# A change to a kernel

A Trainium2 kernel in Tile for eight cores. Each change is traced through the code before it is run; then its result is given, and at the end why.

## The inputs

From the reference program:

~~~python
kernel_name = 'mk_vit_tower_d1_tok_img768_r4_a7be16'
~~~

The reference program's inputs, by name, type and shape, before any split over the cores:

~~~text
x: bfloat16 [64, 3, 224, 224]
L0_tok_ln1_g: bfloat16 [768]
L0_tok_ln1_b: bfloat16 [768]
L0_tok_W: bfloat16 [768, 192]
L0_tok_b: bfloat16 [192]
L0_tok_ln2_g: bfloat16 [192]
L0_tok_ln2_b: bfloat16 [192]
L0_attn_w_qkv: bfloat16 [576, 192]
L0_attn_b_qkv: bfloat16 [576]
L0_attn_w_proj: bfloat16 [192, 192]
L0_attn_b_proj: bfloat16 [192]
L0_ffn_ln1_g: bfloat16 [192]
L0_ffn_ln1_b: bfloat16 [192]
L0_ffn_in_w: bfloat16 [576, 192]
L0_ffn_in_b: bfloat16 [576]
L0_ffn_out_w: bfloat16 [192, 192]
L0_ffn_out_b: bfloat16 [192]
L0_ffn_mlp_w1: bfloat16 [192, 768]
L0_ffn_mlp_b1: bfloat16 [768]
L0_ffn_mlp_w2: bfloat16 [768, 192]
L0_ffn_mlp_b2: bfloat16 [192]
L0_ffn_ln2_g: bfloat16 [192]
L0_ffn_ln2_b: bfloat16 [192]
L0_ffn_gate_w: bfloat16 [4, 192]
L0_ffn_gate_b: bfloat16 [4]
L0_ffn_exp_w1: bfloat16 [4, 192, 768]
L0_ffn_exp_b1: bfloat16 [4, 768]
L0_ffn_exp_w2: bfloat16 [4, 768, 192]
L0_ffn_exp_b2: bfloat16 [4, 192]
~~~

## The kernel

This version passes the check below.

~~~python
import concourse.bass as bass
from concourse import mybir
from concourse.masks import make_identity
F32 = mybir.dt.float32
BF = mybir.dt.bfloat16
ALU = mybir.AluOpType
ACTF = mybir.ActivationFunctionType
NG = 2
NT = 7
P = 112
D = 192
GC = NT * P
EPS = 1e-5
def input_shard_spec():
    return {"x": (("core_a", "core_b", "hbm"), None, None, None)}
class Kern:
    def __init__(self, tc, ins, outs):
        self.tc, self.nc, self.ins, self.out = tc, tc.nc, ins, outs[0]
    def tile(self, shape, dt, name):
        return self.const.tile(shape, dt, name=name)
    def mm(self, shape, dt, name):
        return self.pmm.tile(shape, dt, name=name, tag="mm")
    def load_x(self, g):
        nc = self.nc
        X = self.xp.tile([56, 3, 16, 224], BF, name=f"X{g}", tag="X")
        for b in range(4):
            src = self.ins["x"][4 * g + b].rearrange("c (h q) w -> h c (q w)", q=16)
            (nc.sync if b % 2 == 0 else nc.scalar).dma_start(out=X[14 * b:14 * b + 14].rearrange("h c q w -> h c (q w)"), in_=src)
        return X
    def row_bcast(self, name, n=P):
        t = self.tile([n, D], BF, name=f"bc_{name}")
        self.nc.gpsimd.dma_start(out=t[:], in_=self.ins[name][None, :].to_broadcast([n, D]))
        return t
    def setup(self):
        nc, ins = self.nc, self.ins
        self.ident = self.tile([128, 128], BF, "ident")
        make_identity(nc, self.ident[:])
        self.ones = self.tile([128, 128], BF, "ones")
        nc.vector.memset(self.ones[:], 1.0)
        self.mhalf = self.tile([P, NT], F32, "mhalf")
        nc.vector.memset(self.mhalf[:], -0.5)
        self.tri = self.tile([P, NT, 4, 4], F32, "tri")
        nc.vector.memset(self.tri[:], 0.0)
        for e in range(1, 4):
            nc.vector.memset(self.tri[:, :, e, 0:e], 1.0)
        wtg = self.hp.tile([128, 2, 6, D], BF, name="wtg", tag="hT")
        wt, wg = wtg[:, 0], wtg[:, 1]
        nc.sync.dma_start(out=wt.rearrange("r (ph c) e -> r ph c e", ph=2),
                          in_=ins["L0_tok_W"][:, :].rearrange("(ph r c) e -> r ph c e", ph=2, c=3))
        g1 = self.tile([128, 6], BF, "g1")
        b1 = self.tile([128, 6], BF, "b1")
        for t, n in ((g1, "L0_tok_ln1_g"), (b1, "L0_tok_ln1_b")):
            nc.gpsimd.dma_start(out=t[:].rearrange("r (ph c) -> r ph c", ph=2),
                                in_=ins[n][:].rearrange("(ph r c) -> r ph c", ph=2, c=3))
        nc.vector.tensor_tensor(out=wg, in0=wt, in1=g1[:].unsqueeze(2).to_broadcast([128, 6, D]), op=ALU.mult)
        b1bc = self.tmp.tile([128, 6, P], BF, name="b1bc")
        nc.vector.tensor_copy(out=b1bc[:], in_=b1[:].unsqueeze(2).to_broadcast([128, 6, P]))
        ps = self.mm([128, 2, D], F32, "ps_c")
        for i in range(6):
            nc.tensor.matmul(ps[:, 0, :], lhsT=self.ones[:], rhs=wg[:, i, :], start=i == 0, stop=i == 5)
        for i in range(6):
            nc.tensor.matmul(ps[:P, 1, :], lhsT=b1bc[:, i, :], rhs=wt[:, i, :], start=i == 0, stop=i == 5)
        cs = self.tmp.tile([128, D], F32, name="cs")
        nc.scalar.mul(cs[:], ps[:, 0, :], 1.0 / 768)
        self.wc = self.tile([128, 6, D + 1], BF, "wc")
        nc.vector.tensor_tensor(out=self.wc[:, :, 0:D], in0=wg, in1=cs[:].unsqueeze(1).to_broadcast([128, 6, D]), op=ALU.subtract)
        nc.vector.memset(self.wc[:, :, D:D + 1], 1.0)
        tb = self.row_bcast("L0_tok_b")
        self.cbc = self.tile([P, D], F32, "cbc")
        nc.vector.tensor_tensor(out=self.cbc[:], in0=ps[:P, 1, :], in1=tb[:], op=ALU.add)
        self.g2 = self.row_bcast("L0_tok_ln2_g")
        self.b2 = self.row_bcast("L0_tok_ln2_b")
    def setup_attn(self, l):
        nc, ins = self.nc, self.ins
        wq, bq, wp, bp = (("L0_attn_w_qkv", "L0_attn_b_qkv", "L0_attn_w_proj", "L0_attn_b_proj") if l == 1 else
                          ("L0_ffn_in_w", "L0_ffn_in_b", "L0_ffn_out_w", "L0_ffn_out_b"))
        nat = self.tmp.tile([96, 6, D], BF, name=f"nat{l}", tag="nat")
        nc.sync.dma_start(out=nat[:], in_=ins[wq][:, :].rearrange("(a r) k -> r a k", r=96))
        natp = self.tmp.tile([96, 2, D], BF, name=f"natp{l}", tag="natp")
        nc.sync.dma_start(out=natp[:], in_=ins[wp][:, :].rearrange("(a r) k -> r a k", r=96))
        wqk = self.tile([97, 2, 2, 12, 32], BF, f"wqk{l}")
        wv = self.tile([97, 2, 12, 16], BF, f"wv{l}")
        nc.gpsimd.memset(wqk[:], 0.0)
        order = "k (d h) -> k h d" if l == 1 else "k (h d) -> k h d"
        for kk in range(2):
            ps = self.mm([96, 576], BF, "ps_w")
            for a in range(6):
                nc.tensor.transpose(ps[:, a * 96:(a + 1) * 96], nat[:, a, kk * 96:(kk + 1) * 96], self.ident[:96, :96])
            for s in range(3):
                src = ps[:, s * D:(s + 1) * D].rearrange(order, h=12)
                dst = wv[:96, kk] if s == 2 else wqk[:96, kk, s, :, 0:16]
                nc.vector.tensor_copy(out=dst, in_=src)
        bt = self.tmp.tile([97, 576], BF, name=f"bt{l}", tag="bt")
        nc.gpsimd.dma_start(out=bt[96:97, :], in_=ins[bq][None, :])
        for s in range(3):
            src = bt[96:97, s * D:(s + 1) * D].rearrange(order, h=12)
            dst = wv[96:97, 1] if s == 2 else wqk[96:97, 1, s, :, 0:16]
            nc.vector.tensor_copy(out=dst, in_=src)
        nc.vector.memset(wqk[96:97, 1, 1, :, 16:17], 1.0)
        wpt = self.tile([97, 2, D], BF, f"wpt{l}")
        ps = self.mm([96, 2, D], BF, "ps_wp")
        for kk in range(2):
            for o in range(2):
                nc.tensor.transpose(ps[:, kk, o * 96:(o + 1) * 96], natp[:, o, kk * 96:(kk + 1) * 96], self.ident[:96, :96])
        nc.vector.tensor_copy(out=wpt[:96], in_=ps[:])
        nc.gpsimd.dma_start(out=wpt[96:97, 1, :], in_=ins[bp][None, :])
        return wqk, wv, wpt
    def setup_ffn(self):
        nc, ins = self.nc, self.ins
        w1 = self.tile([97, 2, 5, 768], BF, "w1")
        w2 = self.tile([128, 5, 6, D], BF, "w2")
        for kk in range(2):
            nc.sync.dma_start(out=w1[:96, kk, 4, :], in_=ins["L0_ffn_mlp_w1"][kk * 96:(kk + 1) * 96, :])
            nc.sync.dma_start(out=w1[:96, kk, 0:4, :], in_=ins["L0_ffn_exp_w1"][:, kk * 96:(kk + 1) * 96, :].rearrange("e k h -> k e h"))
        nc.gpsimd.dma_start(out=w1[96:97, 1, 4, :], in_=ins["L0_ffn_mlp_b1"][None, :])
        nc.gpsimd.dma_start(out=w1[96:97, 1, 0:4, :], in_=ins["L0_ffn_exp_b1"][:, :][None, :, :])
        nc.sync.dma_start(out=w2[:, 4], in_=ins["L0_ffn_mlp_w2"][:, :].rearrange("(m r) e -> r m e", r=128))
        for e in range(4):
            nc.sync.dma_start(out=w2[:, e], in_=ins["L0_ffn_exp_w2"][e].rearrange("(m r) e -> r m e", r=128))
        self.w1, self.w2 = w1, w2
        gn = self.tile([4, D], BF, "gn")
        nc.gpsimd.dma_start(out=gn[:], in_=ins["L0_ffn_gate_w"][:, :])
        self.gw = self.tile([97, 2, 4], BF, "gw")
        ps = self.mm([96, 2, 4], BF, "ps_g")
        for kk in range(2):
            nc.tensor.transpose(ps[:, kk, :], gn[:, kk * 96:(kk + 1) * 96], self.ident[:4, :4])
        nc.vector.tensor_copy(out=self.gw[:96], in_=ps[:])
        nc.gpsimd.dma_start(out=self.gw[96:97, 1, :], in_=ins["L0_ffn_gate_b"][None, :])
        self.eb2 = self.tile([4, D], BF, "eb2")
        nc.gpsimd.dma_start(out=self.eb2[:], in_=ins["L0_ffn_exp_b2"][:, :])
        self.mb2 = self.row_bcast("L0_ffn_mlp_b2")
        self.aff = {}
        for k in (1, 2):
            g = self.tile([96, 2, 2], BF, f"aff{k}")
            nc.gpsimd.dma_start(out=g[:, 0, :], in_=ins[f"L0_ffn_ln{k}_g"][:].rearrange("(a r) -> r a", r=96))
            nc.gpsimd.dma_start(out=g[:, 1, :], in_=ins[f"L0_ffn_ln{k}_b"][:].rearrange("(a r) -> r a", r=96))
            gf = self.tile([96, 2, 2], F32, f"afff{k}")
            nc.vector.tensor_copy(out=gf[:], in_=g[:])
            self.aff[k] = gf
    def rsqrt(self, out, var, eps):
        nc = self.nc
        nc.gpsimd.tensor_scalar(out=out, in0=var, scalar1=eps, scalar2=None, op0=ALU.add)
        nc.gpsimd.tensor_tensor(out=out, in0=out, in1=self.mhalf[:], op=ALU.pow)
    def stats(self, src, name):
        nc = self.nc
        st = self.work.tile([P, NT, 6], F32, name=f"st_{name}", tag="st")
        mv = self.work.tile([P, NT, 2], F32, name=f"mv_{name}", tag="mv")
        for t in range(NT):
            nc.vector.bn_stats(out=st[:, t, :], in_=src[:, t, :])
            nc.vector.bn_aggr(out=mv[:, t, :], in_=st[:, t, :])
        return mv
    def apply(self, dst, src, mean, rstd):
        for t in range(NT):
            self.nc.vector.tensor_scalar(out=dst[:, t, :], in0=src[:, t, :], scalar1=mean[:, t:t + 1] if not isinstance(mean, bass.AP) else mean[:, t:t + 1],
                                         scalar2=rstd[:, t:t + 1], op0=ALU.subtract, op1=ALU.mult)
    def flip(self, src, name, aff=None, img=False):
        nc = self.nc
        xT = self.xt.tile([97, 2, GC], BF, name=f"xT_{name}", tag="xT")
        nc.gpsimd.memset(xT[96:97, 1, :], 1.0)
        for kk in range(2):
            ps = self.mm([96, GC], BF, f"psT_{name}")
            for t in range(NT):
                nc.tensor.transpose(ps[:, t * P:(t + 1) * P], src[:, t, kk * 96:(kk + 1) * 96], self.ident[:P, :P])
            dst, sp = xT[:96, kk, :], ps[:]
            if img:
                dst = dst.rearrange("k (b u h) -> k u b h", b=4, h=14)
                sp = sp.rearrange("k (u b h) -> k u b h", b=4, h=14)
            if aff is None:
                nc.vector.tensor_copy(out=dst, in_=sp)
            else:
                nc.vector.tensor_scalar(out=dst, in0=sp, scalar1=aff[:, 0, kk:kk + 1], scalar2=aff[:, 1, kk:kk + 1],
                                        op0=ALU.mult, op1=ALU.add)
        return xT
    def tok(self, g):
        nc = self.nc
        X = self.load_x(g)
        yr = self.big.tile([P, NT, D + 2], F32, name=f"yr{g}", tag="b1")
        for t in range(NT):
            ps = self.mm([128, 6, P], BF, "psX")
            for wh in range(2):
                w = 7 * wh + t
                xs = self.work.tile([56, 768], BF, name="xs", tag="xs", bufs=4)
                nc.vector.tensor_copy(out=xs[:].rearrange("p (a w) -> p a w", w=16), in_=X[:, :, :, w * 16:(w + 1) * 16].rearrange("p c q w -> p (c q) w"))
                for ph in range(2):
                    for c in range(3):
                        nc.tensor.transpose(ps[:, ph * 3 + c, 56 * wh:56 * wh + 56], xs[:, c * 256 + ph * 128:c * 256 + (ph + 1) * 128], self.ident[:56, :56])
            xk = self.work.tile([128, 6, P], BF, name="xk", tag="xk")
            nc.vector.tensor_copy(out=xk[:], in_=ps[:])
            sq = self.work.tile([128, 6, P], BF, name="sq", tag="sq")
            nc.scalar.activation(out=sq[:], in_=ps[:], func=ACTF.Square)
            py = self.mm([P, D + 2], F32, "py")
            for i in range(6):
                nc.tensor.matmul(py[:, 0:D + 1], lhsT=xk[:, i, :], rhs=self.wc[:, i, :], start=i == 0, stop=i == 5)
            for i in range(6):
                nc.tensor.matmul(py[:, D + 1:D + 2], lhsT=sq[:, i, :], rhs=self.ones[:, 0:1], start=i == 0, stop=i == 5)
            nc.scalar.copy(yr[:, t, :], py[:])
        m = self.work.tile([P, NT], F32, name=f"m{g}", tag="m")
        rs = self.work.tile([P, NT], F32, name=f"rs{g}", tag="rs")
        nc.vector.tensor_scalar(out=m[:], in0=yr[:, :, D], scalar1=1.0 / 768, scalar2=None, op0=ALU.mult)
        nc.vector.tensor_tensor(out=m[:], in0=m[:], in1=m[:], op=ALU.mult)
        nc.vector.scalar_tensor_tensor(out=rs[:], in0=yr[:, :, D + 1], scalar=1.0 / 768, in1=m[:], op0=ALU.mult, op1=ALU.subtract)
        self.rsqrt(rs[:], rs[:], EPS)
        y = yr[:, :, 0:D]
        for t in range(NT):
            nc.vector.scalar_tensor_tensor(out=y[:, t, :], in0=yr[:, t, 0:D], scalar=rs[:, t:t + 1], in1=self.cbc[:], op0=ALU.mult, op1=ALU.add)
        mv = self.stats(y, f"y{g}")
        rs2 = self.work.tile([P, NT], F32, name=f"rs2{g}", tag="rs")
        self.rsqrt(rs2[:], mv[:, :, 1], EPS)
        z = y
        self.apply(z, y, mv[:, :, 0], rs2)
        h0 = self.tile([P, NT, D], BF, f"h0_{g}")
        nc.gpsimd.tensor_tensor(out=z, in0=z, in1=self.g2[:].unsqueeze(1).to_broadcast([P, NT, D]), op=ALU.mult)
        nc.gpsimd.tensor_tensor(out=h0[:], in0=z, in1=self.b2[:].unsqueeze(1).to_broadcast([P, NT, D]), op=ALU.add)
        return h0
    def attn(self, l, g, xT, W):
        nc = self.nc
        wqk, wv, wpt = W
        qk = [self.qkp.tile([128, 3, 4, 196], BF, name=f"qk{l}{g}{s}", tag=f"qk{s}") for s in range(2)]
        for s in range(2):
            for j in range(3):
                for ip in range(2):
                    ps = self.mm([128, 392], F32, "psqk")
                    for kk in range(2):
                        nc.tensor.matmul(ps[:], lhsT=wqk[:96 + kk, kk, s].rearrange("k h d -> k (h d)")[:, j * 128:(j + 1) * 128],
                                         rhs=xT[:96 + kk, kk, ip * 392:(ip + 1) * 392], start=kk == 0, stop=kk == 1)
                    nc.vector.tensor_copy(out=qk[s][:, j, 2 * ip:2 * ip + 2, :].rearrange("p b c -> p (b c)"), in_=ps[:])
        v = self.qkp.tile([P, 4, 2, 12, 17], BF, name=f"v{l}{g}", tag="v")
        nc.gpsimd.memset(v[:, :, :, :, 16:17], 1.0)
        for b in range(4):
            ps = self.mm([P, 2, D], F32, "psv")
            for ch in range(2):
                for kk in range(2):
                    lhs = xT[:96 + kk, kk, b * 196 + 84 * ch:b * 196 + 84 * ch + P]
                    nc.tensor.matmul(ps[:, ch, :], lhsT=lhs, rhs=wv[:96 + kk, kk].rearrange("k h d -> k (h d)"), start=kk == 0, stop=kk == 1)
            nc.vector.tensor_copy(out=v[:, b, :, :, 0:16], in_=ps[:].rearrange("p c (h d) -> p c h d", d=16))
        aT = self.qkp.tile([97, 2, NT * 2, 56], BF, name=f"aT{l}{g}", tag="aT")
        nc.gpsimd.memset(aT[96:97, 1], 1.0)
        q, k = qk
        for b in range(4):
            po = self.ppo.tile([128, 2, 12, 17], F32, name="po", tag="po")
            for j in range(3):
                for hp in range(2):
                    S = self.psS.tile([P, 2, 512], F32, name="S", tag="S")
                    for i in range(2):
                        r = 32 * (2 * hp + i)
                        for ch in range(2):
                            nc.tensor.matmul(S[:, i, ch * 196:(ch + 1) * 196], lhsT=k[r:r + 32, j, b, 84 * ch:84 * ch + 112],
                                             rhs=q[r:r + 32, j, b, :], start=True, stop=True, tile_position=(r, 0))
                    pt = self.pp.tile([P, 2, 392], BF, name="pt", tag="pt")
                    nc.scalar.activation(out=pt[:], in_=S[:, :, 0:392], func=ACTF.Exp, scale=0.25)
                    for i in range(2):
                        h = 4 * j + 2 * hp + i
                        for qc in range(2):
                            for ch in range(2):
                                kn = 84 if ch == 0 else P
                                c0 = ch * 196 + 68 * qc
                                nc.tensor.matmul(po[:, qc, h, :], lhsT=pt[:kn, i, c0:c0 + 128], rhs=v[:kn, b, ch, h, :],
                                                 start=ch == 0, stop=ch == 1, skip_group_check=True)
            rec = self.work.tile([128, 2, 12, 1], F32, name="rec", tag="rec")
            nc.vector.reciprocal(out=rec[:], in_=po[:, :, :, 16:17])
            at = self.work.tile([128, 2, 12, 16], BF, name="at", tag="at")
            nc.vector.tensor_tensor(out=at[:], in0=po[:, :, :, 0:16], in1=rec[:].to_broadcast([128, 2, 12, 16]), op=ALU.mult)
            pt = self.mm([96, 2, 2, 128], BF, "pat")
            for kk in range(2):
                for qc in range(2):
                    nc.tensor.transpose(pt[:, kk, qc, :], at[:, qc].rearrange("p h d -> p (h d)")[:, kk * 96:(kk + 1) * 96], self.ident[:])
            for qc, (u0, u1, c0) in enumerate(((0, 9, 0), (9, 14, 58))):
                nc.vector.tensor_copy(out=aT[:96, :, u0:u1, b * 14:(b + 1) * 14],
                                      in_=pt[:, :, qc, c0:c0 + 14 * (u1 - u0)].rearrange("k a (u h) -> k a u h", h=14))
        def proj(ps, t):
            for kk in range(2):
                nc.tensor.matmul(ps, lhsT=aT[:96 + kk, kk, 2 * t:2 * t + 2, :].rearrange("k u p -> k (u p)"), rhs=wpt[:96 + kk, kk, :], start=kk == 0, stop=kk == 1)
        return proj
    def add_proj(self, proj, res, out):
        for t0 in range(0, NT, 2):
            n = min(2, NT - t0)
            ps = self.mm([P, 2, D], F32, "psp")
            for i in range(n):
                proj(ps[:, i, :], t0 + i)
            self.nc.vector.tensor_tensor(out=out[:, t0:t0 + n, :], in0=ps[:, 0:n, :], in1=res[:, t0:t0 + n, :], op=ALU.add)
    def expert(self, e, xT, t0, n):
        nc = self.nc
        hT = self.hp.tile([128, 6, 4 * P], BF, name="hT", tag="hT")
        N = n * P
        for mp in range(3):
            S = self.psS.tile([128, 2, 512], F32, name="S", tag="S")
            for i in range(2):
                m = 2 * mp + i
                for kk in range(2):
                    nc.tensor.matmul(S[:, i, 0:N], lhsT=self.w1[:96 + kk, kk, e, m * 128:(m + 1) * 128],
                                     rhs=xT[:96 + kk, kk, t0 * P:t0 * P + N], start=kk == 0, stop=kk == 1)
            nc.scalar.activation(out=hT[:, 2 * mp:2 * mp + 2, 0:N], in_=S[:, :, 0:N], func=ACTF.Gelu)
        return hT
    def w2mm(self, e, hT, ps, i):
        for m in range(6):
            self.nc.tensor.matmul(ps, lhsT=hT[:, m, i * P:(i + 1) * P], rhs=self.w2[:, e, m, :], start=m == 0, stop=m == 5)
    def ffn(self, g, h1, x1):
        nc = self.nc
        chunks = ((0, 4), (4, 3))
        xT = self.flip(x1, f"m{g}")
        x1b = self.big.tile([P, NT, D], F32, name=f"x1b{g}", tag="b1")
        nc.gpsimd.tensor_tensor(out=x1b[:], in0=x1[:], in1=self.mb2[:].unsqueeze(1).to_broadcast([P, NT, D]), op=ALU.add)
        x2 = x1b
        for t0, n in chunks:
            hT = self.expert(4, xT, t0, n)
            for i in range(n):
                ps = self.mm([P, D], F32, "psm")
                self.w2mm(4, hT, ps[:], i)
                nc.vector.tensor_tensor(out=x2[:, t0 + i, :], in0=ps[:], in1=x1b[:, t0 + i, :], op=ALU.add)
        mv = self.stats(x2, f"x2{g}")
        rs = self.work.tile([P, NT], F32, name=f"rsm{g}", tag="rs")
        self.rsqrt(rs[:], mv[:, :, 1], EPS)
        xm = self.work.tile([P, NT, D], BF, name=f"xm{g}", tag="xn")
        self.apply(xm, x2, mv[:, :, 0], rs)
        xT = self.flip(xm, f"e{g}", self.aff[2])
        base = self.big.tile([P, NT, D], F32, name=f"base{g}", tag="base")
        nc.gpsimd.tensor_tensor(out=base[:], in0=x2[:], in1=h1[:], op=ALU.add)
        pg = self.mm([P, NT, 4], F32, "pg")
        for t in range(NT):
            for kk in range(2):
                nc.tensor.matmul(pg[:, t, :], lhsT=xT[:96 + kk, kk, t * P:(t + 1) * P], rhs=self.gw[:96 + kk, kk, :], start=kk == 0, stop=kk == 1)
        W = lambda n, s: self.work.tile(s, F32, name=f"{n}{g}", tag=n)
        lg = W("lg", [P, NT, 4])
        nc.vector.tensor_copy(out=lg[:], in_=pg[:])
        sh = [P, NT, 4, 4]
        le, lo = lg[:].unsqueeze(3).to_broadcast(sh), lg[:].unsqueeze(2).to_broadcast(sh)
        c1, c2 = W("c1", sh), W("c2", sh)
        nc.vector.tensor_tensor(out=c1[:], in0=lo, in1=le, op=ALU.is_gt)
        nc.vector.tensor_tensor(out=c2[:], in0=lo, in1=le, op=ALU.is_equal)
        nc.vector.tensor_tensor(out=c2[:], in0=c2[:], in1=self.tri[:], op=ALU.mult)
        nc.vector.tensor_tensor(out=c1[:], in0=c1[:], in1=c2[:], op=ALU.add)
        sel, tmp, ss = W("sel", [P, NT, 4]), W("tmp", [P, NT, 4]), W("ss", [P, NT, 1])
        nc.vector.reduce_sum(out=sel[:].unsqueeze(3), in_=c1[:], axis=mybir.AxisListType.X)
        nc.vector.tensor_scalar(out=sel[:], in0=sel[:], scalar1=1.5, scalar2=None, op0=ALU.is_lt)
        nc.vector.tensor_tensor(out=tmp[:], in0=sel[:], in1=lg[:], op=ALU.mult)
        nc.vector.reduce_sum(out=ss[:], in_=tmp[:], axis=mybir.AxisListType.X)
        nc.vector.scalar_tensor_tensor(out=tmp[:], in0=ss[:].to_broadcast([P, NT, 4]), scalar=-0.5, in1=lg[:], op0=ALU.mult, op1=ALU.add)
        nc.scalar.activation(out=tmp[:], in_=tmp[:], func=ACTF.Tanh)
        nc.vector.tensor_scalar(out=tmp[:], in0=tmp[:], scalar1=0.5, scalar2=0.5, op0=ALU.mult, op1=ALU.add)
        gt = W("gt", [P, NT, 4])
        nc.vector.tensor_tensor(out=gt[:], in0=tmp[:], in1=sel[:], op=ALU.mult)
        gb = self.work.tile([P, NT, 4], BF, name=f"gb{g}", tag="gb")
        nc.vector.tensor_copy(out=gb[:], in_=gt[:])
        pgt = self.mm([4, GC], BF, "pgt")
        for t in range(NT):
            nc.tensor.transpose(pgt[:, t * P:(t + 1) * P], gb[:, t, :], self.ident[:P, :P])
        gT = self.work.tile([4, GC], BF, name=f"gT{g}", tag="gT")
        nc.vector.tensor_copy(out=gT[:], in_=pgt[:])
        for t0 in range(0, NT, 2):
            n = min(2, NT - t0)
            ps = self.mm([P, 2, D], F32, "psb")
            for i in range(n):
                nc.tensor.matmul(ps[:, i, :], lhsT=gT[:, (t0 + i) * P:(t0 + i + 1) * P], rhs=self.eb2[:], start=True, stop=True)
            nc.vector.tensor_tensor(out=base[:, t0:t0 + n, :], in0=ps[:, 0:n, :], in1=base[:, t0:t0 + n, :], op=ALU.add)
        res = self.tile([P, NT, D], BF, f"res{g}")
        for t0, n in chunks:
            for e in range(4):
                hT = self.expert(e, xT, t0, n)
                for i in range(n):
                    ps = self.mm([P, D], F32, "pse")
                    self.w2mm(e, hT, ps[:], i)
                    t = t0 + i
                    nc.vector.scalar_tensor_tensor(out=(res if e == 3 else base)[:, t, :], in0=ps[:], scalar=gt[:, t, e:e + 1],
                                                   in1=base[:, t, :], op0=ALU.mult, op1=ALU.add)
        return res
    def share(self, g, res):
        nc, tc = self.nc, self.tc
        every = self.xp.tile([P, 8, NT * D], BF, name=f"every{g}", tag="X")
        with tc.collective(replica_groups=[list(range(8))], shared_outs=[every[:]], sems=1) as cc:
            (recv,) = cc.sems
            inc = cc.remote_dma_broadcast_einops(every[:], res[:].rearrange("p t e -> p (t e)"), remote_sem=recv, repeat="R p f -> S p R f")
            cc.wait_inc(recv, 16, acquire=[every[:]])
        for r in range(8):
            for wh in range(2):
                out = self.out[8 * r + 4 * g:8 * r + 4 * g + 4].rearrange("b (h w t) e -> w (b h) (t e)", w=2, t=NT)[wh]
                (nc.sync if wh == 0 else nc.scalar).dma_start(out=out, in_=every[56 * wh:56 * wh + 56, r])
    def run(self):
        nc, tc = self.nc, self.tc
        with (tc.sbuf_pool(name="const", bufs=1) as self.const, tc.sbuf_pool(name="xp", bufs=2) as self.xp,
              tc.sbuf_pool(name="work", bufs=2) as self.work, tc.sbuf_pool(name="tmp", bufs=1) as self.tmp, tc.sbuf_pool(name="big", bufs=1) as self.big, tc.sbuf_pool(name="xt", bufs=2) as self.xt,
              tc.sbuf_pool(name="qkp", bufs=2) as self.qkp, tc.sbuf_pool(name="pp", bufs=4) as self.pp,
              tc.sbuf_pool(name="hp", bufs=2) as self.hp,
              tc.psum_pool(name="psS", bufs=2) as self.psS, tc.psum_pool(name="pmm", bufs=3) as self.pmm,
              tc.psum_pool(name="ppo", bufs=1) as self.ppo):
            self.setup()
            h0 = [self.tok(0)]
            W1 = self.setup_attn(1)
            h0.append(self.tok(1))
            W2 = self.setup_attn(2)
            self.setup_ffn()
            st = [dict(h0=h0[g]) for g in range(NG)]
            for stage in (self.layer1, self.layer2):
                for g in range(NG):
                    stage(g, st[g], W1 if stage == self.layer1 else W2)
            for g in range(NG):
                self.share(g, self.ffn(g, st[g]["h1"], st[g]["x1"]))
    def layer1(self, g, s, W):
        nc = self.nc
        mv = self.stats(s["h0"], f"h0{g}")
        rs = self.work.tile([P, NT], F32, name=f"rsa{g}", tag="rs")
        self.rsqrt(rs[:], mv[:, :, 1], EPS)
        xn = self.work.tile([P, NT, D], BF, name=f"xa{g}", tag="xn")
        self.apply(xn, s["h0"], mv[:, :, 0], rs)
        proj = self.attn(1, g, self.flip(xn, f"a{g}", img=True), W)
        s["h1"] = self.tile([P, NT, D], BF, f"h1_{g}")
        self.add_proj(proj, s["h0"], s["h1"])
    def layer2(self, g, s, W):
        nc = self.nc
        h1 = s["h1"]
        mv = self.stats(h1, f"h1{g}")
        rs = self.work.tile([P, NT], F32, name=f"rsb{g}", tag="rs")
        self.rsqrt(rs[:], mv[:, :, 1], EPS)
        x = self.work.tile([P, NT, D], BF, name=f"x{g}", tag="x")
        self.apply(x, h1, mv[:, :, 0], rs)
        r2 = self.work.tile([P, NT], F32, name=f"r2{g}", tag="r2")
        nc.vector.tensor_tensor(out=r2[:], in0=rs[:], in1=rs[:], op=ALU.mult)
        nc.vector.tensor_tensor(out=r2[:], in0=r2[:], in1=mv[:, :, 1], op=ALU.mult)
        self.rsqrt(r2[:], r2[:], EPS)
        nc.vector.tensor_tensor(out=r2[:], in0=r2[:], in1=rs[:], op=ALU.mult)
        xn = self.work.tile([P, NT, D], BF, name=f"xb{g}", tag="xn")
        self.apply(xn, h1, mv[:, :, 0], r2)
        proj = self.attn(2, g, self.flip(xn, f"b{g}", self.aff[1], img=True), W)
        s["x1"] = self.work.tile([P, NT, D], BF, name=f"x1{g}", tag="x1")
        self.add_proj(proj, x, s["x1"])
def kernel(tc, ins, outs):
    Kern(tc, ins, outs).run()
~~~

## The check

Each version is built for the chip and then run in the instruction-level simulator with its race detector on. The run must end, and the outputs must be finite and agree with the reference within bounds. A version can fail by a data race, a semaphore race, a deadlock, NaN or inf, wrong values, a read of memory that it has not written, or a refusal by the build. The simulator fills memory that was never written with NaN and refuses most reads of bytes that still belong to an earlier tile. Tile gives a tile its slot at its first write; tiles of one tag take their slots in the order in which the code first writes them, while other ready work may be reordered; a deadlock over slots is found when the kernel is built. The race detector takes semaphore waits and drains, with what follows from them, as order. Queue order serves between TensorE's matmuls and transposes, except in the row-tile case below; on another engine it does not order a compute instruction's write after an earlier compute instruction's read, whatever the distance. It also counts as data races, when nothing orders them, two engines on one PSUM bank and 32-partition quadrant, reads included; two matmuls from different row tiles of one tiling mode into one bank and quadrant; and two Pool instructions in which different Q7 cores both read or both write the same 16 partitions, the cores being counted from each operand's start partition. A wait on an engine's compute instruction covers its earlier compute instructions. Most reads of SBUF or PSUM bytes last written under another tensor's name are refused, padding included.

## Change 1, to the kernel above

~~~diff
--- before.py
+++ after.py
@@ -11,6 +11,7 @@
 D = 192
 GC = NT * P
 EPS = 1e-5
+CHUNKS = ((0, 4), (4, 3))
 def input_shard_spec():
     return {"x": (("core_a", "core_b", "hbm"), None, None, None)}
 class Kern:
@@ -20,12 +21,13 @@
         return self.const.tile(shape, dt, name=name)
     def mm(self, shape, dt, name):
         return self.pmm.tile(shape, dt, name=name, tag="mm")
-    def load_x(self, g):
-        nc = self.nc
-        X = self.xp.tile([56, 3, 16, 224], BF, name=f"X{g}", tag="X")
-        for b in range(4):
-            src = self.ins["x"][4 * g + b].rearrange("c (h q) w -> h c (q w)", q=16)
-            (nc.sync if b % 2 == 0 else nc.scalar).dma_start(out=X[14 * b:14 * b + 14].rearrange("h c q w -> h c (q w)"), in_=src)
+    def load_x(self):
+        X = self.xp.tile([120, 3, 16, 224], BF, name="X", tag="X")
+        for g in range(NG):
+            for b in range(4):
+                src = self.ins["x"][4 * g + b].rearrange("c (h q) w -> h c (q w)", q=16)
+                lo = 64 * g + 14 * b
+                self.nc.sync.dma_start(out=X[lo:lo + 14].rearrange("h c q w -> h c (q w)"), in_=src)
         return X
     def row_bcast(self, name, n=P):
         t = self.tile([n, D], BF, name=f"bc_{name}")
@@ -45,7 +47,7 @@
             nc.vector.memset(self.tri[:, :, e, 0:e], 1.0)
         wtg = self.hp.tile([128, 2, 6, D], BF, name="wtg", tag="hT")
         wt, wg = wtg[:, 0], wtg[:, 1]
-        nc.sync.dma_start(out=wt.rearrange("r (ph c) e -> r ph c e", ph=2),
+        nc.scalar.dma_start(out=wt.rearrange("r (ph c) e -> r ph c e", ph=2),
                           in_=ins["L0_tok_W"][:, :].rearrange("(ph r c) e -> r ph c e", ph=2, c=3))
         g1 = self.tile([128, 6], BF, "g1")
         b1 = self.tile([128, 6], BF, "b1")
@@ -75,12 +77,11 @@
         wq, bq, wp, bp = (("L0_attn_w_qkv", "L0_attn_b_qkv", "L0_attn_w_proj", "L0_attn_b_proj") if l == 1 else
                           ("L0_ffn_in_w", "L0_ffn_in_b", "L0_ffn_out_w", "L0_ffn_out_b"))
         nat = self.tmp.tile([96, 6, D], BF, name=f"nat{l}", tag="nat")
-        nc.sync.dma_start(out=nat[:], in_=ins[wq][:, :].rearrange("(a r) k -> r a k", r=96))
+        nc.scalar.dma_start(out=nat[:], in_=ins[wq][:, :].rearrange("(a r) k -> r a k", r=96))
         natp = self.tmp.tile([96, 2, D], BF, name=f"natp{l}", tag="natp")
-        nc.sync.dma_start(out=natp[:], in_=ins[wp][:, :].rearrange("(a r) k -> r a k", r=96))
-        wqk = self.tile([97, 2, 2, 12, 32], BF, f"wqk{l}")
+        nc.scalar.dma_start(out=natp[:], in_=ins[wp][:, :].rearrange("(a r) k -> r a k", r=96))
+        wqk = self.tile([97, 2, 2, 12, 16], BF, f"wqk{l}")
         wv = self.tile([97, 2, 12, 16], BF, f"wv{l}")
-        nc.gpsimd.memset(wqk[:], 0.0)
         order = "k (d h) -> k h d" if l == 1 else "k (h d) -> k h d"
         for kk in range(2):
             ps = self.mm([96, 576], BF, "ps_w")
@@ -88,15 +89,14 @@
                 nc.tensor.transpose(ps[:, a * 96:(a + 1) * 96], nat[:, a, kk * 96:(kk + 1) * 96], self.ident[:96, :96])
             for s in range(3):
                 src = ps[:, s * D:(s + 1) * D].rearrange(order, h=12)
-                dst = wv[:96, kk] if s == 2 else wqk[:96, kk, s, :, 0:16]
+                dst = wv[:96, kk] if s == 2 else wqk[:96, kk, s]
                 nc.vector.tensor_copy(out=dst, in_=src)
         bt = self.tmp.tile([97, 576], BF, name=f"bt{l}", tag="bt")
         nc.gpsimd.dma_start(out=bt[96:97, :], in_=ins[bq][None, :])
         for s in range(3):
             src = bt[96:97, s * D:(s + 1) * D].rearrange(order, h=12)
-            dst = wv[96:97, 1] if s == 2 else wqk[96:97, 1, s, :, 0:16]
+            dst = wv[96:97, 1] if s == 2 else wqk[96:97, 1, s]
             nc.vector.tensor_copy(out=dst, in_=src)
-        nc.vector.memset(wqk[96:97, 1, 1, :, 16:17], 1.0)
         wpt = self.tile([97, 2, D], BF, f"wpt{l}")
         ps = self.mm([96, 2, D], BF, "ps_wp")
         for kk in range(2):
@@ -140,90 +140,112 @@
     def rsqrt(self, out, var, eps):
         nc = self.nc
         nc.gpsimd.tensor_scalar(out=out, in0=var, scalar1=eps, scalar2=None, op0=ALU.add)
-        nc.gpsimd.tensor_tensor(out=out, in0=out, in1=self.mhalf[:], op=ALU.pow)
-    def stats(self, src, name):
-        nc = self.nc
-        st = self.work.tile([P, NT, 6], F32, name=f"st_{name}", tag="st")
-        mv = self.work.tile([P, NT, 2], F32, name=f"mv_{name}", tag="mv")
-        for t in range(NT):
-            nc.vector.bn_stats(out=st[:, t, :], in_=src[:, t, :])
-            nc.vector.bn_aggr(out=mv[:, t, :], in_=st[:, t, :])
-        return mv
-    def apply(self, dst, src, mean, rstd):
-        for t in range(NT):
-            self.nc.vector.tensor_scalar(out=dst[:, t, :], in0=src[:, t, :], scalar1=mean[:, t:t + 1] if not isinstance(mean, bass.AP) else mean[:, t:t + 1],
-                                         scalar2=rstd[:, t:t + 1], op0=ALU.subtract, op1=ALU.mult)
-    def flip(self, src, name, aff=None, img=False):
-        nc = self.nc
+        nc.gpsimd.tensor_tensor(out=out, in0=out, in1=self.mhalf[:, 0:out.shape[-1]], op=ALU.pow)
+    def stats(self, src, t0, n, want_var=False):
+        nc = self.nc
+        st = self.work.tile([P, 4, 6], F32, name="st", tag="st")
+        mv = self.work.tile([P, 4, 2], F32, name="mv", tag="mv", bufs=4)
+        for i in range(n):
+            nc.vector.bn_stats(out=st[:, i, :], in_=src[:, t0 + i, :])
+            nc.vector.bn_aggr(out=mv[:, i, :], in_=st[:, i, :])
+        rs = self.work.tile([P, 4], F32, name="rstd", tag="rstd", bufs=4)
+        self.rsqrt(rs[:, 0:n], mv[:, 0:n, 1], EPS)
+        return (mv[:, :, 0], rs) if not want_var else (mv[:, :, 0], rs, mv[:, :, 1])
+    def apply(self, dst, d0, src, t0, n, mean, rstd):
+        for i in range(n):
+            self.nc.vector.tensor_scalar(out=dst[:, d0 + i, :], in0=src[:, t0 + i, :], scalar1=mean[:, i:i + 1],
+                                         scalar2=rstd[:, i:i + 1], op0=ALU.subtract, op1=ALU.mult)
+    def new_xT(self, name):
         xT = self.xt.tile([97, 2, GC], BF, name=f"xT_{name}", tag="xT")
-        nc.gpsimd.memset(xT[96:97, 1, :], 1.0)
+        self.nc.gpsimd.memset(xT[96:97, 1, :], 1.0)
+        return xT
+    def flip(self, xT, src, s0, t0, n, aff=None, img=False):
+        nc = self.nc
         for kk in range(2):
-            ps = self.mm([96, GC], BF, f"psT_{name}")
-            for t in range(NT):
-                nc.tensor.transpose(ps[:, t * P:(t + 1) * P], src[:, t, kk * 96:(kk + 1) * 96], self.ident[:P, :P])
-            dst, sp = xT[:96, kk, :], ps[:]
+            ps = self.mm([96, 4 * P], BF, "psT")
+            for i in range(n):
+                nc.tensor.transpose(ps[:, i * P:(i + 1) * P], src[:, s0 + i, kk * 96:(kk + 1) * 96], self.ident[:P, :P])
+            dst, sp = xT[:96, kk, t0 * P:(t0 + n) * P], ps[:, 0:n * P]
             if img:
-                dst = dst.rearrange("k (b u h) -> k u b h", b=4, h=14)
+                dst = xT[:96, kk, :].rearrange("k (b u h) -> k u b h", b=4, h=14)[:, 2 * t0:2 * (t0 + n)]
                 sp = sp.rearrange("k (u b h) -> k u b h", b=4, h=14)
             if aff is None:
                 nc.vector.tensor_copy(out=dst, in_=sp)
             else:
                 nc.vector.tensor_scalar(out=dst, in0=sp, scalar1=aff[:, 0, kk:kk + 1], scalar2=aff[:, 1, kk:kk + 1],
                                         op0=ALU.mult, op1=ALU.add)
-        return xT
-    def tok(self, g):
-        nc = self.nc
-        X = self.load_x(g)
-        yr = self.big.tile([P, NT, D + 2], F32, name=f"yr{g}", tag="b1")
-        for t in range(NT):
-            ps = self.mm([128, 6, P], BF, "psX")
-            for wh in range(2):
-                w = 7 * wh + t
-                xs = self.work.tile([56, 768], BF, name="xs", tag="xs", bufs=4)
-                nc.vector.tensor_copy(out=xs[:].rearrange("p (a w) -> p a w", w=16), in_=X[:, :, :, w * 16:(w + 1) * 16].rearrange("p c q w -> p (c q) w"))
-                for ph in range(2):
-                    for c in range(3):
-                        nc.tensor.transpose(ps[:, ph * 3 + c, 56 * wh:56 * wh + 56], xs[:, c * 256 + ph * 128:c * 256 + (ph + 1) * 128], self.ident[:56, :56])
-            xk = self.work.tile([128, 6, P], BF, name="xk", tag="xk")
-            nc.vector.tensor_copy(out=xk[:], in_=ps[:])
-            sq = self.work.tile([128, 6, P], BF, name="sq", tag="sq")
-            nc.scalar.activation(out=sq[:], in_=ps[:], func=ACTF.Square)
-            py = self.mm([P, D + 2], F32, "py")
-            for i in range(6):
-                nc.tensor.matmul(py[:, 0:D + 1], lhsT=xk[:, i, :], rhs=self.wc[:, i, :], start=i == 0, stop=i == 5)
-            for i in range(6):
-                nc.tensor.matmul(py[:, D + 1:D + 2], lhsT=sq[:, i, :], rhs=self.ones[:, 0:1], start=i == 0, stop=i == 5)
-            nc.scalar.copy(yr[:, t, :], py[:])
-        m = self.work.tile([P, NT], F32, name=f"m{g}", tag="m")
-        rs = self.work.tile([P, NT], F32, name=f"rs{g}", tag="rs")
-        nc.vector.tensor_scalar(out=m[:], in0=yr[:, :, D], scalar1=1.0 / 768, scalar2=None, op0=ALU.mult)
-        nc.vector.tensor_tensor(out=m[:], in0=m[:], in1=m[:], op=ALU.mult)
-        nc.vector.scalar_tensor_tensor(out=rs[:], in0=yr[:, :, D + 1], scalar=1.0 / 768, in1=m[:], op0=ALU.mult, op1=ALU.subtract)
-        self.rsqrt(rs[:], rs[:], EPS)
-        y = yr[:, :, 0:D]
-        for t in range(NT):
-            nc.vector.scalar_tensor_tensor(out=y[:, t, :], in0=yr[:, t, 0:D], scalar=rs[:, t:t + 1], in1=self.cbc[:], op0=ALU.mult, op1=ALU.add)
-        mv = self.stats(y, f"y{g}")
-        rs2 = self.work.tile([P, NT], F32, name=f"rs2{g}", tag="rs")
-        self.rsqrt(rs2[:], mv[:, :, 1], EPS)
-        z = y
-        self.apply(z, y, mv[:, :, 0], rs2)
-        h0 = self.tile([P, NT, D], BF, f"h0_{g}")
-        nc.gpsimd.tensor_tensor(out=z, in0=z, in1=self.g2[:].unsqueeze(1).to_broadcast([P, NT, D]), op=ALU.mult)
-        nc.gpsimd.tensor_tensor(out=h0[:], in0=z, in1=self.b2[:].unsqueeze(1).to_broadcast([P, NT, D]), op=ALU.add)
+    def tok(self, X):
+        nc = self.nc
+        E = self.tile([120, 288], F32, "E")
+        nc.gpsimd.memset(E[:], 0.0)
+        nc.vector.tensor_copy(out=E[:, P:P + 120], in_=self.ident[:120, :120])
+        ssq = self.tile([120, 2 * NT], F32, "ssq")
+        yr = [self.big.tile([P, NT, D + 1], F32, name=f"yr{g}", tag="b1") for g in range(NG)]
+        h0 = [self.tile([P, NT, D], BF, f"h0_{g}") for g in range(NG)]
+        for t0, n in CHUNKS:
+            for t in range(t0, t0 + n):
+                xk = self.work.tile([128, NG, 6, P], BF, name="xk", tag="xk")
+                for wh in range(2):
+                    w = NT * wh + t
+                    pix = X[:, :, :, w * 16:(w + 1) * 16].rearrange("p c q w -> p (c q) w")
+                    xs = self.work.tile([120, 768], BF, name="xs", tag="xs", bufs=3)
+                    nc.vector.tensor_copy(out=xs[:].rearrange("p (a w) -> p a w", w=16), in_=pix)
+                    sq = self.work.tile([120, 768], BF, name="sq", tag="sq", bufs=1)
+                    nc.scalar.activation(out=sq[:], in_=xs[:], func=ACTF.Square, accum_out=ssq[:, w:w + 1])
+                    ps = self.mm([128, 6, 120], BF, "psX")
+                    for ph in range(2):
+                        for c in range(3):
+                            nc.tensor.transpose(ps[:, ph * 3 + c, :], xs[:, c * 256 + ph * 128:c * 256 + (ph + 1) * 128], self.ident[:120, :120])
+                    for g in range(NG):
+                        eng = nc.vector.tensor_copy if g == 0 else nc.scalar.copy
+                        eng(xk[:, g, :, 56 * wh:56 * wh + 56], ps[:, :, 64 * g:64 * g + 56])
+                py = self.psS.tile([P, NG, 512], F32, name="py", tag="S")
+                for g in range(NG):
+                    for i in range(6):
+                        nc.tensor.matmul(py[:, g, 0:D + 1], lhsT=xk[:, g, i, :], rhs=self.wc[:, i, :], start=i == 0, stop=i == 5)
+                    nc.vector.tensor_copy(out=yr[g][:, t, :], in_=py[:, g, 0:D + 1])
+            for g in range(NG):
+                pq = self.mm([P, NT], F32, "pq")
+                lo = 64 * g
+                for wh in range(2):
+                    c0 = P + lo - 56 * wh
+                    nc.tensor.matmul(pq[:, 0:n], lhsT=E[lo:lo + 56, c0:c0 + P], rhs=ssq[lo:lo + 56, NT * wh + t0:NT * wh + t0 + n],
+                                     start=wh == 0, stop=wh == 1)
+                m = self.work.tile([P, NT], F32, name="m", tag="m")
+                rs = self.work.tile([P, NT], F32, name="rs", tag="rs")
+                sl = slice(t0, t0 + n)
+                nc.vector.tensor_scalar(out=m[:, 0:n], in0=yr[g][:, sl, D], scalar1=1.0 / 768, scalar2=None, op0=ALU.mult)
+                nc.vector.tensor_tensor(out=m[:, 0:n], in0=m[:, 0:n], in1=m[:, 0:n], op=ALU.mult)
+                nc.vector.scalar_tensor_tensor(out=rs[:, 0:n], in0=pq[:, 0:n], scalar=1.0 / 768, in1=m[:, 0:n], op0=ALU.mult, op1=ALU.subtract)
+                self.rsqrt(rs[:, 0:n], rs[:, 0:n], EPS)
+                y = yr[g][:, :, 0:D]
+                for t in range(t0, t0 + n):
+                    nc.vector.scalar_tensor_tensor(out=y[:, t, :], in0=y[:, t, :], scalar=rs[:, t - t0:t - t0 + 1], in1=self.cbc[:], op0=ALU.mult, op1=ALU.add)
+                z = self.work.tile([P, 4, D], BF, name="z", tag="z")
+                mean, rs2 = self.stats(y, t0, n)
+                self.apply(z, 0, y, t0, n, mean, rs2)
+                bc = lambda v: v[:].unsqueeze(1).to_broadcast([P, n, D])
+                nc.vector.tensor_tensor(out=z[:, 0:n, :], in0=z[:, 0:n, :], in1=bc(self.g2), op=ALU.mult)
+                nc.vector.tensor_tensor(out=h0[g][:, sl, :], in0=z[:, 0:n, :], in1=bc(self.b2), op=ALU.add)
         return h0
     def attn(self, l, g, xT, W):
         nc = self.nc
         wqk, wv, wpt = W
-        qk = [self.qkp.tile([128, 3, 4, 196], BF, name=f"qk{l}{g}{s}", tag=f"qk{s}") for s in range(2)]
-        for s in range(2):
-            for j in range(3):
+        q = self.qkp.tile([96, 2, GC], BF, name=f"q{l}{g}", tag="q")
+        k = self.qkp.tile([97, 2, GC], BF, name=f"k{l}{g}", tag="k")
+        nc.gpsimd.memset(k[96:97], 1.0)
+        for s, dst in ((0, q), (1, k)):
+            for m in range(2):
                 for ip in range(2):
-                    ps = self.mm([128, 392], F32, "psqk")
+                    ps = self.mm([96, 392], F32, "psqk")
                     for kk in range(2):
-                        nc.tensor.matmul(ps[:], lhsT=wqk[:96 + kk, kk, s].rearrange("k h d -> k (h d)")[:, j * 128:(j + 1) * 128],
+                        nc.tensor.matmul(ps[:], lhsT=wqk[:96 + kk, kk, s].rearrange("k h d -> k (h d)")[:, m * 96:(m + 1) * 96],
                                          rhs=xT[:96 + kk, kk, ip * 392:(ip + 1) * 392], start=kk == 0, stop=kk == 1)
-                    nc.vector.tensor_copy(out=qk[s][:, j, 2 * ip:2 * ip + 2, :].rearrange("p b c -> p (b c)"), in_=ps[:])
+                    nc.vector.tensor_copy(out=dst[:96, m, ip * 392:(ip + 1) * 392], in_=ps[:])
+            if s == 0:
+                qm = self.qm[g]
+                for i in range(6):
+                    nc.sync.dma_start(out=qm[16 * i:16 * i + 16, :, i, :], in_=q[16 * i:16 * i + 16])
         v = self.qkp.tile([P, 4, 2, 12, 17], BF, name=f"v{l}{g}", tag="v")
         nc.gpsimd.memset(v[:, :, :, :, 16:17], 1.0)
         for b in range(4):
@@ -235,26 +257,23 @@
             nc.vector.tensor_copy(out=v[:, b, :, :, 0:16], in_=ps[:].rearrange("p c (h d) -> p c h d", d=16))
         aT = self.qkp.tile([97, 2, NT * 2, 56], BF, name=f"aT{l}{g}", tag="aT")
         nc.gpsimd.memset(aT[96:97, 1], 1.0)
-        q, k = qk
         for b in range(4):
             po = self.ppo.tile([128, 2, 12, 17], F32, name="po", tag="po")
-            for j in range(3):
-                for hp in range(2):
+            for m in range(2):
+                for pr in range(3):
                     S = self.psS.tile([P, 2, 512], F32, name="S", tag="S")
-                    for i in range(2):
-                        r = 32 * (2 * hp + i)
-                        for ch in range(2):
-                            nc.tensor.matmul(S[:, i, ch * 196:(ch + 1) * 196], lhsT=k[r:r + 32, j, b, 84 * ch:84 * ch + 112],
-                                             rhs=q[r:r + 32, j, b, :], start=True, stop=True, tile_position=(r, 0))
+                    for ch in range(2):
+                        nc.tensor.matmul(S[:, ch, 0:392], lhsT=k[:, m, b * 196 + 84 * ch:b * 196 + 84 * ch + P],
+                                         rhs=qm[:, m, 2 * pr:2 * pr + 2, b * 196:(b + 1) * 196], start=True, stop=True)
                     pt = self.pp.tile([P, 2, 392], BF, name="pt", tag="pt")
                     nc.scalar.activation(out=pt[:], in_=S[:, :, 0:392], func=ACTF.Exp, scale=0.25)
                     for i in range(2):
-                        h = 4 * j + 2 * hp + i
+                        h = 6 * m + 2 * pr + i
                         for qc in range(2):
                             for ch in range(2):
                                 kn = 84 if ch == 0 else P
-                                c0 = ch * 196 + 68 * qc
-                                nc.tensor.matmul(po[:, qc, h, :], lhsT=pt[:kn, i, c0:c0 + 128], rhs=v[:kn, b, ch, h, :],
+                                c0 = i * 196 + 68 * qc
+                                nc.tensor.matmul(po[:, qc, h, :], lhsT=pt[:kn, ch, c0:c0 + 128], rhs=v[:kn, b, ch, h, :],
                                                  start=ch == 0, stop=ch == 1, skip_group_check=True)
             rec = self.work.tile([128, 2, 12, 1], F32, name="rec", tag="rec")
             nc.vector.reciprocal(out=rec[:], in_=po[:, :, :, 16:17])
@@ -296,24 +315,25 @@
             self.nc.tensor.matmul(ps, lhsT=hT[:, m, i * P:(i + 1) * P], rhs=self.w2[:, e, m, :], start=m == 0, stop=m == 5)
     def ffn(self, g, h1, x1):
         nc = self.nc
-        chunks = ((0, 4), (4, 3))
-        xT = self.flip(x1, f"m{g}")
+        xT = self.new_xT(f"m{g}")
+        for t0, n in CHUNKS:
+            self.flip(xT, x1, t0, t0, n)
         x1b = self.big.tile([P, NT, D], F32, name=f"x1b{g}", tag="b1")
         nc.gpsimd.tensor_tensor(out=x1b[:], in0=x1[:], in1=self.mb2[:].unsqueeze(1).to_broadcast([P, NT, D]), op=ALU.add)
         x2 = x1b
-        for t0, n in chunks:
+        xTe = self.new_xT(f"e{g}")
+        xm = self.work.tile([P, NT, D], BF, name=f"xm{g}", tag="xn")
+        for t0, n in CHUNKS:
             hT = self.expert(4, xT, t0, n)
             for i in range(n):
                 ps = self.mm([P, D], F32, "psm")
                 self.w2mm(4, hT, ps[:], i)
                 nc.vector.tensor_tensor(out=x2[:, t0 + i, :], in0=ps[:], in1=x1b[:, t0 + i, :], op=ALU.add)
-        mv = self.stats(x2, f"x2{g}")
-        rs = self.work.tile([P, NT], F32, name=f"rsm{g}", tag="rs")
-        self.rsqrt(rs[:], mv[:, :, 1], EPS)
-        xm = self.work.tile([P, NT, D], BF, name=f"xm{g}", tag="xn")
-        self.apply(xm, x2, mv[:, :, 0], rs)
-        xT = self.flip(xm, f"e{g}", self.aff[2])
-        base = self.big.tile([P, NT, D], F32, name=f"base{g}", tag="base")
+            mean, rs = self.stats(x2, t0, n)
+            self.apply(xm, t0, x2, t0, n, mean, rs)
+            self.flip(xTe, xm, t0, t0, n, self.aff[2])
+        xT = xTe
+        base = self.big.tile([P, NT, D], F32, name=f"base{g}", tag="base", bufs=1)
         nc.gpsimd.tensor_tensor(out=base[:], in0=x2[:], in1=h1[:], op=ALU.add)
         pg = self.mm([P, NT, 4], F32, "pg")
         for t in range(NT):
@@ -353,7 +373,7 @@
                 nc.tensor.matmul(ps[:, i, :], lhsT=gT[:, (t0 + i) * P:(t0 + i + 1) * P], rhs=self.eb2[:], start=True, stop=True)
             nc.vector.tensor_tensor(out=base[:, t0:t0 + n, :], in0=ps[:, 0:n, :], in1=base[:, t0:t0 + n, :], op=ALU.add)
         res = self.tile([P, NT, D], BF, f"res{g}")
-        for t0, n in chunks:
+        for t0, n in CHUNKS:
             for e in range(4):
                 hT = self.expert(e, xT, t0, n)
                 for i in range(n):
@@ -377,15 +397,20 @@
     def run(self):
         nc, tc = self.nc, self.tc
         with (tc.sbuf_pool(name="const", bufs=1) as self.const, tc.sbuf_pool(name="xp", bufs=2) as self.xp,
-              tc.sbuf_pool(name="work", bufs=2) as self.work, tc.sbuf_pool(name="tmp", bufs=1) as self.tmp, tc.sbuf_pool(name="big", bufs=1) as self.big, tc.sbuf_pool(name="xt", bufs=2) as self.xt,
+              tc.sbuf_pool(name="work", bufs=2) as self.work, tc.sbuf_pool(name="tmp", bufs=1) as self.tmp, tc.sbuf_pool(name="big", bufs=2) as self.big, tc.sbuf_pool(name="xt", bufs=2) as self.xt,
               tc.sbuf_pool(name="qkp", bufs=2) as self.qkp, tc.sbuf_pool(name="pp", bufs=4) as self.pp,
               tc.sbuf_pool(name="hp", bufs=2) as self.hp,
               tc.psum_pool(name="psS", bufs=2) as self.psS, tc.psum_pool(name="pmm", bufs=3) as self.pmm,
               tc.psum_pool(name="ppo", bufs=1) as self.ppo):
+            X = self.load_x()
             self.setup()
-            h0 = [self.tok(0)]
+            h0 = self.tok(X)
             W1 = self.setup_attn(1)
-            h0.append(self.tok(1))
+            self.qm = []
+            for g in range(NG):
+                qm = self.xp.tile([97, 2, 6, GC], BF, name=f"qm{g}", tag="X")
+                nc.gpsimd.memset(qm[:], 0.0)
+                self.qm.append(qm)
             W2 = self.setup_attn(2)
             self.setup_ffn()
             st = [dict(h0=h0[g]) for g in range(NG)]
@@ -395,31 +420,33 @@
             for g in range(NG):
                 self.share(g, self.ffn(g, st[g]["h1"], st[g]["x1"]))
     def layer1(self, g, s, W):
-        nc = self.nc
-        mv = self.stats(s["h0"], f"h0{g}")
-        rs = self.work.tile([P, NT], F32, name=f"rsa{g}", tag="rs")
-        self.rsqrt(rs[:], mv[:, :, 1], EPS)
+        h0 = s["h0"]
         xn = self.work.tile([P, NT, D], BF, name=f"xa{g}", tag="xn")
-        self.apply(xn, s["h0"], mv[:, :, 0], rs)
-        proj = self.attn(1, g, self.flip(xn, f"a{g}", img=True), W)
+        xT = self.new_xT(f"a{g}")
+        for t0, n in CHUNKS:
+            mean, rs = self.stats(h0, t0, n)
+            self.apply(xn, t0, h0, t0, n, mean, rs)
+            self.flip(xT, xn, t0, t0, n, img=True)
+        proj = self.attn(1, g, xT, W)
         s["h1"] = self.tile([P, NT, D], BF, f"h1_{g}")
-        self.add_proj(proj, s["h0"], s["h1"])
+        self.add_proj(proj, h0, s["h1"])
     def layer2(self, g, s, W):
         nc = self.nc
         h1 = s["h1"]
-        mv = self.stats(h1, f"h1{g}")
-        rs = self.work.tile([P, NT], F32, name=f"rsb{g}", tag="rs")
-        self.rsqrt(rs[:], mv[:, :, 1], EPS)
         x = self.work.tile([P, NT, D], BF, name=f"x{g}", tag="x")
-        self.apply(x, h1, mv[:, :, 0], rs)
-        r2 = self.work.tile([P, NT], F32, name=f"r2{g}", tag="r2")
-        nc.vector.tensor_tensor(out=r2[:], in0=rs[:], in1=rs[:], op=ALU.mult)
-        nc.vector.tensor_tensor(out=r2[:], in0=r2[:], in1=mv[:, :, 1], op=ALU.mult)
-        self.rsqrt(r2[:], r2[:], EPS)
-        nc.vector.tensor_tensor(out=r2[:], in0=r2[:], in1=rs[:], op=ALU.mult)
         xn = self.work.tile([P, NT, D], BF, name=f"xb{g}", tag="xn")
-        self.apply(xn, h1, mv[:, :, 0], r2)
-        proj = self.attn(2, g, self.flip(xn, f"b{g}", self.aff[1], img=True), W)
+        xT = self.new_xT(f"b{g}")
+        for t0, n in CHUNKS:
+            mean, rs, var = self.stats(h1, t0, n, True)
+            self.apply(x, t0, h1, t0, n, mean, rs)
+            r2 = self.work.tile([P, 4], F32, name=f"r2{g}", tag="r2")
+            nc.vector.tensor_tensor(out=r2[:, 0:n], in0=rs[:, 0:n], in1=rs[:, 0:n], op=ALU.mult)
+            nc.vector.tensor_tensor(out=r2[:, 0:n], in0=r2[:, 0:n], in1=var[:, 0:n], op=ALU.mult)
+            self.rsqrt(r2[:, 0:n], r2[:, 0:n], EPS)
+            for i in range(n):
+                nc.vector.tensor_scalar(out=xn[:, t0 + i, :], in0=x[:, t0 + i, :], scalar1=r2[:, i:i + 1], scalar2=None, op0=ALU.mult)
+            self.flip(xT, xn, t0, t0, n, self.aff[1], img=True)
+        proj = self.attn(2, g, xT, W)
         s["x1"] = self.work.tile([P, NT, D], BF, name=f"x1{g}", tag="x1")
         self.add_proj(proj, x, s["x1"])
 def kernel(tc, ins, outs):
~~~

### Trace

1. Hunks in diff order.
 - `CHUNKS` becomes global.
 - `load_x` makes one tile `X` `[120, 3, 16, 224]` (tag "X", xp), filled by eight sync DMAs at `lo = 64 * g + 14 * b`.
 - The weight loads `wt`, `nat` and `natp` move to the scalar queue.
 - `wqk` shrinks from 32 to 16 per head; its memset and ones column go.
 - `stats`, `apply` and `flip` work per chunk, and `new_xT` makes the tile.
 - `tok` handles both groups: new `E`, `ssq`, two `yr` slots, `py` on tag "S", `pq` on "mm".
 - `attn` uses q `[96,2,784]`, k `[97,2,784]` and block-masked `qm` `[97,2,6,784]`.
 - `ffn`, `layer1` and `layer2` are chunked; `run` sets `big` to bufs 2 and makes two `qm` tiles on tag "X".

2. Who writes X? For g=0, b=0..3, `lo` is 0, 14, 28, 42, so rows 0..55. For g=1 it is 64, 78, 92, 106, so rows 64..119. The destination is `X[lo:lo + 14]` each time. Rows 56..63 are in no DMA, and no memset of `X` is printed. The tile is the first of its tag, so no earlier tile of that tag stands behind those rows.

3. Who reads X? In the first trip (t=0, wh=0, w=0), `pix = X[:, :, :, w * 16:(w + 1) * 16]` covers all 120 partitions. `nc.vector.tensor_copy(out=xs[:]..., in_=pix)` then copies 120 partitions by 768 elements. Does some slice drop rows 56..63? `xs` is `[120, 768]` and the copy names the whole of it, so partitions 56..63 are read. The middle trip (t=3, wh=1, w=10) and the last (t=6, wh=1, w=13) read the same eight rows at other columns. Those bytes were never written under the name X. This read happens on every schedule, since no instruction anywhere supplies the rows.

4. What would the values do if the read were let through? Rows 56..63 of `xs` hold NaN. Square then puts NaN in `ssq[56:64]`, but `pq` takes `ssq[lo:lo + 56]`, rows 0..55 or 64..119, so that path drops them. The transpose contracts over 120 partitions with `self.ident[:120, :120]`. The Trainium skill's TensorE page gives a PE transpose as a matmul of the data with identity. NaN times zero would spread if the simulator multiplies; if it moves data, only columns 56..63 hold NaN, and `ps[:, :, 64 * g:64 * g + 56]` skips them. Either way, the unwritten read in step 3 comes earlier.

5. Does `E` select the right rows? `E[:, 112:232]` is the identity. For g=1, wh=1, `c0 = 112 + 64 - 56 = 120` and the slice ends at 232; for wh=0 it is 176 to 288, inside 288. Output column j pairs with p = lo - 56·wh + j, so row p goes to j = p - lo + 56·wh. That matches the (w half, row) layout. The memset of `E` covers the rest.

6. Row tiles in `pq`: g=0 uses partitions 0..55 and g=1 uses 64..119. Could both write one bank? Each g takes its own `pq` tile in "mm" with three slots, and both wh matmuls of one tile start at the same partition. A slot's next writer waits for the release after the vector read. This closes.

7. PSUM sharing: `psX` is read by vector for g=0 and scalar for g=1, in one bank. Tile orders same-bank accesses of two engines within a tensor, so no conflict stands. Banks: S 2×2, mm 3, po 1 (2·12·17·4 = 1632 bytes), total 8. `py` `[P, 2, 512]` F32 matches S.

8. Attention: `q` rows 16i..16i+15 go to `qm[16 * i:16 * i + 16, :, i, :]`; the other rows stay zero from the memset. Row 96 of `k` is 1 against zero in `qm`, adding 0. For m=1, pr=2, i=1, h = 6+4+1 = 11, in agreement with `m * 96` columns of 6 heads by 16. The score width is 2·196 = 392 floats, 1568 bytes. The last `c0` is 196+68 = 264, and 264+128 = 392. Layer 2 rewrites the same blocks, so the zeros remain valid.

9. Tag "X": X takes one slot, `qm0` the other, `qm1` waits for X's last reader, `every0` waits for `qm0`, `every1` for `qm1`. Both `qm` tiles end their use in layer 2, before `share`. No cycle appears. `yr` has two slots for its two tiles, and `x1b` follows later.

10. Space, in bytes, with small tiles rounded to 32: const about 56,900; xp 2·21504 = 43008; work 39232; tmp 6336; big 2·5408+5376 = 16192; xt 6272; qkp 2·12672 = 25344; pp 6272; hp 10752. The sum is about 210,300. The SBUF page gives roughly 208 KiB usable, 212,992. It fits by about 2.6 KB.

11. Chunked statistics: `mv` and `rstd` have four slots and `mhalf[:, 0:n]` fits the shape. In `layer2`, `xn` is `x` times `r2`, where `r2` is the second rsqrt; the factor `rs` is already in `x`, so the product agrees up to bf16 rounding. In `ffn`, both `xT` tiles fit xt's two slots.

12. Weighing: the one fault is the read in step 3 of partitions 56..63 of `X`, written by nothing and certain on every schedule, met in the first trip of `tok`. It is forecast as an unwritten read; the nearest alternative is its being reported as NaN through step 4. The other places closed.

Verdict before the run: it reads memory that it has not written, or goes out of bounds (chance of passing: 4 in 100).

### Result

The version read memory that it had not written, or went out of bounds.

~~~text
concourse.bass_interp.WorkerFailure: Worker process crashed during simulation: 1 (exit code 1), 2 (exit code 1), 3 (exit code 1), 4 (exit code 1), 5 (exit code 1), 6 (exit code 1), 7 (exit code 1), 8 (exit code 1)
Worker 1 raised RuntimeError: Attempt to read data for sbuf tensor X_130 (id: 6) accessed memory that's partially uninitialized
(The other workers' errors are in this exception's `raised`, and on stderr.)
~~~

## Trying a fix

Steps 2 and 3 found it: X_130 is the [120, 3, 16, 224] tile of load_x, and its rows 56..63, which no DMA fills, are the uninitialized part read by the 120-partition copy into xs. The repair tried here gives those rows finite bytes before tok.

~~~diff
--- before.py
+++ after.py
@@ -24,4 +24,5 @@
     def load_x(self):
         X = self.xp.tile([120, 3, 16, 224], BF, name="X", tag="X")
+        self.nc.vector.memset(X[32:64], 0.0)
         for g in range(NG):
             for b in range(4):
~~~

The memset covers rows 32..63 from a quadrant start; Tile orders the overlapping DMAs after it, so rows 32..55 get image data and 56..63 stay zero. Their transpose columns and ssq rows are skipped. No space is added, and running on VectorE avoids Q7 core overlap with later qm memsets. Remaining risk: the first read stopped the run, so a race or a rounding error in the rewritten tok, attention or layer2 may still be hidden. Chance of passing: 77 in 100.

The patched version passed the check.

The run confirms that a writer for rows 56..63 suffices for the simulator; the patched version was not run on a chip. The patch cures the fault and keeps all of the change. Since the memset starts at row 32, the group 0 DMAs for b=2 and b=3, which write rows 28..41 and 42..55, wait for it. The pass does not test any single hunk alone.

## Why change 1 failed

The deciding rule comes from the stated check: most reads, this VectorE copy among them, may not touch bytes that were never written, whether or not their results are used later. Before the change, each X had 56 rows and its four 14-row DMAs filled them all, so the copy into the `[56, 768]` tile `xs` had no gap to meet.

On a chip, stale bytes would enter each transpose over 120 partitions. The Trainium skill's TensorE page describes that transpose as a matmul with identity. Whether a stale NaN would reach the kept columns was not run, so harm there is unclear.

The trace in hindsight. Steps 2 and 3 decided it. Recounted: w is 10 and 13 in the middle and last trips, `E` ends at column 288, the banks total 8, and the space comes to about 210,400 bytes against about 208 KiB. The failing run reached the simulator, so it settles the doubts over space (step 10) and slot deadlock (step 9). The patched version, which differs only by the added memset, passed, which supports the closures in steps 5 to 8 and 11 for the simulator. Step 4's question of NaN spreading through the transpose stays open, since the patched rows hold zeros.

To carry over. When two groups are packed into one tile at starts 0 and 64, list the partitions each DMA writes and compare them with the partitions of every full-height VectorE copy; a gap such as rows 56 to 63 needs a writer, or the copy must leave it out, even if its results are discarded.
